# Block quantisation rewritten to round through float16 subnormals with 16-bit power-of-two scales

A Trainium2 kernel in raw Bass, reviewed for correctness before it was run.

## The reference

~~~python
import numpy as np
import jax
import jax.numpy as jnp
def _softmax(x, axis=-1):
    return jax.nn.softmax(x, axis=axis)
def _gelu(x):
    return jax.nn.gelu(x, approximate=True)
def _silu(x):
    return jax.nn.silu(x)
def _sigmoid(x):
    return jax.nn.sigmoid(x)
def _layernorm(x, axis=-1, eps=1e-05):
    m = jnp.mean(x, axis=axis, keepdims=True)
    v = jnp.var(x, axis=axis, keepdims=True)
    return (x - m) / jnp.sqrt(v + eps)
def _scatter_add(tgt, idx, src, axis=0):
    return tgt.at[idx].add(src)
def _segment_sum(src, seg, n):
    return jax.ops.segment_sum(src, seg, n)
kernel_name = 'mk_seq_postln_d1_jaxref_r4_80e6c5'
def setup_inputs(seed: int=0):
    np.random.seed(seed)
    _w = jnp.asarray
    def _L0_attn_setup():
        import jax, jax.numpy as jnp
        import numpy as np
        N_EMBD = 256
        N_HEAD = 16
        HEAD_SIZE = N_EMBD // N_HEAD
        B, T = (8, 1024)
        EPS = 0.001
        key = jax.random.key(seed)
        k1, k2, k3 = jax.random.split(key, 3)
        x = jax.random.normal(k1, (B, T, N_EMBD), dtype=jnp.float32)
        Wqkv = jax.random.normal(k2, (3 * N_EMBD, N_EMBD), dtype=jnp.float32) * 0.02
        bqkv = jnp.zeros((3 * N_EMBD,), dtype=jnp.float32)
        Wproj = jax.random.normal(k3, (N_EMBD, N_EMBD), dtype=jnp.float32) * 0.02
        bproj = jnp.zeros((N_EMBD,), dtype=jnp.float32)
        scale = jnp.asarray(1.0 / np.sqrt(HEAD_SIZE), dtype=jnp.float32)
        return {'x': x, 'Wqkv': Wqkv, 'bqkv': bqkv, 'Wproj': Wproj, 'bproj': bproj, 'scale': scale}
    _L0_attn_in = _L0_attn_setup()
    def _L0_ffn_setup():
        import jax, jax.numpy as jnp
        import numpy as np
        B, S, N_EMBD = (4, 1024, 256)
        HIDDEN = 4 * N_EMBD
        M_BITS_FC = 3
        M_BITS_PROJ = 3
        BLOCK_K = 32
        def block_quant(v, m_bits, bk):
            *lead, K = v.shape
            vb = v.reshape(*lead, K // bk, bk)
            amax = jnp.max(jnp.abs(vb), axis=-1, keepdims=True)
            tiny = jnp.asarray(2.0 ** (-126), v.dtype)
            e = jnp.floor(jnp.log2(jnp.maximum(amax, tiny)))
            scale = jnp.exp2(e - m_bits)
            q = jnp.round(vb / scale) * scale
            q = vb + jax.lax.stop_gradient(q - vb)
            return q.reshape(v.shape)
        def lowprec_linear(x, w, b, m_bits, bk):
            xq = block_quant(x, m_bits, bk)
            wq = block_quant(w, m_bits, bk)
            return jnp.einsum('bsk,nk->bsn', xq, wq) + b
        key = jax.random.key(seed)
        k0, k1, k2 = jax.random.split(key, 3)
        x = jax.random.normal(k0, (B, S, N_EMBD), jnp.float32)
        w_fc = jax.random.normal(k1, (HIDDEN, N_EMBD), jnp.float32) * (1.0 / np.sqrt(N_EMBD))
        b_fc = jnp.zeros((HIDDEN,), jnp.float32)
        w_proj = jax.random.normal(k2, (N_EMBD, HIDDEN), jnp.float32) * (1.0 / np.sqrt(HIDDEN))
        b_proj = jnp.zeros((N_EMBD,), jnp.float32)
        return {'x': x, 'w_fc': w_fc, 'b_fc': b_fc, 'w_proj': w_proj, 'b_proj': b_proj}
    _L0_ffn_in = _L0_ffn_setup()
    _d = {'L0_attn_x': _L0_attn_in['x'], 'L0_attn_Wqkv': _L0_attn_in['Wqkv'], 'L0_attn_bqkv': _L0_attn_in['bqkv'], 'L0_attn_Wproj': _L0_attn_in['Wproj'], 'L0_attn_bproj': _L0_attn_in['bproj'], 'L0_attn_scale': _L0_attn_in['scale'], 'L0_ffn_w_fc': _L0_ffn_in['w_fc'], 'L0_ffn_b_fc': _L0_ffn_in['b_fc'], 'L0_ffn_w_proj': _L0_ffn_in['w_proj'], 'L0_ffn_b_proj': _L0_ffn_in['b_proj']}
    _x0 = _d['L0_attn_x']
    _d['L0_attn_x'] = jax.random.normal(jax.random.fold_in(jax.random.key(seed), 1), (2, 2048, 256), dtype=_x0.dtype)
    del _x0
    return _d
def reference(L0_attn_x, L0_attn_Wqkv, L0_attn_bqkv, L0_attn_Wproj, L0_attn_bproj, L0_attn_scale, L0_ffn_w_fc, L0_ffn_b_fc, L0_ffn_w_proj, L0_ffn_b_proj):
    def _L0_attn_ref(x, Wqkv, bqkv, Wproj, bproj, scale):
        import jax, jax.numpy as jnp
        import numpy as np
        N_EMBD = 256
        N_HEAD = 16
        HEAD_SIZE = N_EMBD // N_HEAD
        B, T = (8, 1024)
        EPS = 0.001
        Bsz, Tlen, C = x.shape
        H, D = (N_HEAD, HEAD_SIZE)
        qkv = jnp.einsum('btc,ec->bte', x, Wqkv) + bqkv
        q, k, v = jnp.split(qkv, 3, axis=-1)
        q = q.reshape(Bsz, Tlen, H, D) * scale
        k = k.reshape(Bsz, Tlen, H, D) * scale
        v = v.reshape(Bsz, Tlen, H, D)
        q = jax.nn.elu(q) + 1.0
        k = jax.nn.elu(k) + 1.0
        kv = k * v
        k_cumsum = jnp.cumsum(k, axis=1)
        kv_cumsum = jnp.cumsum(kv, axis=1)
        denom = jnp.einsum('bthd,bthd->bth', q, k_cumsum)
        denom = jnp.clip(denom, EPS, None)[..., None]
        y = q * kv_cumsum / denom
        y = y.reshape(Bsz, Tlen, C)
        return jnp.einsum('btc,ec->bte', y, Wproj) + bproj
    def _L0_ffn_ref(x, w_fc, b_fc, w_proj, b_proj):
        import jax, jax.numpy as jnp
        import numpy as np
        B, S, N_EMBD = (4, 1024, 256)
        HIDDEN = 4 * N_EMBD
        M_BITS_FC = 3
        M_BITS_PROJ = 3
        BLOCK_K = 32
        def block_quant(v, m_bits, bk):
            *lead, K = v.shape
            vb = v.reshape(*lead, K // bk, bk)
            amax = jnp.max(jnp.abs(vb), axis=-1, keepdims=True)
            tiny = jnp.asarray(2.0 ** (-126), v.dtype)
            e = jnp.floor(jnp.log2(jnp.maximum(amax, tiny)))
            scale = jnp.exp2(e - m_bits)
            q = jnp.round(vb / scale) * scale
            q = vb + jax.lax.stop_gradient(q - vb)
            return q.reshape(v.shape)
        def lowprec_linear(x, w, b, m_bits, bk):
            xq = block_quant(x, m_bits, bk)
            wq = block_quant(w, m_bits, bk)
            return jnp.einsum('bsk,nk->bsn', xq, wq) + b
        h = lowprec_linear(x, w_fc, b_fc, M_BITS_FC, BLOCK_K)
        h = jax.nn.gelu(h, approximate=False)
        return lowprec_linear(h, w_proj, b_proj, M_BITS_PROJ, BLOCK_K)
    x = L0_attn_x
    x = _layernorm(x + _L0_attn_ref(x, L0_attn_Wqkv, L0_attn_bqkv, L0_attn_Wproj, L0_attn_bproj, L0_attn_scale), axis=-1)
    x = _layernorm(x + _L0_ffn_ref(x, L0_ffn_w_fc, L0_ffn_b_fc, L0_ffn_w_proj, L0_ffn_b_proj), axis=-1)
    return x
_drawn_inputs = setup_inputs
def setup_inputs(seed=0):
    import zlib
    import numpy as np
    out = dict(_drawn_inputs(seed))
    spreads = {'L0_attn_bqkv': (0.0, 0.1),
     'L0_attn_bproj': (0.0, 0.1),
     'L0_ffn_b_fc': (0.0, 0.1),
     'L0_ffn_b_proj': (0.0, 0.1)}
    factors = {'L0_attn_Wqkv': 4.485}
    for name, (base, spread) in spreads.items():
        noise = np.random.default_rng([zlib.crc32(name.encode()), seed]).standard_normal(out[name].shape)
        drawn = base * np.exp(spread * noise) if base else spread * noise
        out[name] = jnp.asarray(drawn.astype(out[name].dtype))
    for name, factor in factors.items():
        out[name] = (out[name] * factor).astype(out[name].dtype)
    return out
~~~

## The kernel before

This version passed the check below.

Parts that the change does not touch are left out, as marked.

~~~python
from contextlib import ExitStack
import concourse.bass as bass
from concourse import mybir
F32 = mybir.dt.float32
BF16 = mybir.dt.bfloat16
U32 = mybir.dt.uint32
ALU = mybir.AluOpType
ACT = mybir.ActivationFunctionType
AX_X = mybir.AxisListType.X
P = 128
HEADS = 16
LN_EPS = 1e-5
DEN_EPS = 1e-3
BLOCK_K = 32
MANTISSA = 3
EXPONENT_BITS = 0x7F800000
TINY = 2.0 ** -126
ROUNDER = 1.5 * 2.0 ** (23 - MANTISSA)
def wait(engine, sem, value):
    if isinstance(value, int) and value <= 0:
        return
    engine.wait_ge(sem, value)
def block_kernel(nc, x, Wqkv, bqkv, Wproj, bproj, scale, w_fc, b_fc, w_pr, b_pr, out):
    BATCH, T, C = x.shape
    HID = w_fc.shape[0]
    CC = C // P
    TILES = 4
    TOK = TILES * P
    ROUNDS = T // TOK
    CHUNKS = BATCH * ROUNDS
    E = 3 * C // P
    HC = HID // P
    HALF = HID // 2
    HD = C // HEADS
    HPC = P // HD
    XB = C // BLOCK_K
    HB = HID // BLOCK_K
    NB = (HID + 2 * C) // P
    WARM_UP = 20
    assert BATCH == 2 and CC == 2 and E == 6 and HALF == 512 and TOK == 512
    x_d = x.rearrange("b (r t p) c -> b r p t c", t=TILES, p=P)
    out_d = out.rearrange("b (r t p) c -> b r p t c", t=TILES, p=P)
    with ExitStack() as ctx:
        def sb(name, shape, dt=F32):
            return ctx.enter_context(nc.sbuf_tensor(name, shape, dt))
        def bank(name):
            return ctx.enter_context(nc.psum_tensor(name, [P, 512], F32))
        def sem(name):
            return ctx.enter_context(nc.semaphore(name))
        ident = sb("ident", [P, P])
        ident16 = sb("ident16", [P, P], BF16)
        headmask = sb("headmask", [P, HPC])
        ones_k = sb("ones_k", [P, P], BF16)
        minus_half = sb("minus_half", [P, TILES])
        Wqkv_sb = sb("Wqkv_sb", [P, E, C])
        WqkvT = sb("WqkvT", [P, CC, 3 * C])
        Wproj_sb = sb("Wproj_sb", [P, CC, C])
        WprojT = sb("WprojT", [P, CC, C])
        w_fcT = sb("w_fcT", [P, CC, HID], BF16)
        w_prT = sb("w_prT", [P, HC, C], BF16)
        w_amax = sb("w_amax", [P, 2, HC * XB])
        bqkv_sb = sb("bqkv_sb", [P, E])
        zbias = sb("zbias", [P, 4])
        zbias1 = sb("zbias1", [P, 4])
        zbias_neg = sb("zbias_neg", [P, 4])
        scale_sb = sb("scale_sb", [P, 1])
        b_cols = sb("b_cols", [P, NB])
        b_rest = sb("b_rest", [P, NB])
        b_part = sb("b_part", [P, 3, NB], BF16)
        bias_rows = sb("bias_rows", [P, HID + 2 * C], BF16)
        x_sb = sb("x_sb", [P, 2, TILES, C])
        xT = sb("xT", [P, CC, TOK])
        expz = sb("expz", [P, 2, CC, TOK])
        qf = sb("qf", [P, CC, TOK])
        kf = sb("kf", [P, CC, TOK])
        kv = sb("kv", [P, CC, TOK])
        ksum = sb("ksum", [P, BATCH, CC, TOK])
        kvsum = sb("kvsum", [P, BATCH, CC, TOK])
        qk = sb("qk", [P, CC, TOK])
        num = sb("num", [P, CC, TOK])
        y = sb("y", [P, CC, TOK])
        ones_row = sb("ones_row", [P, TOK])
        den = sb("den", [P, TILES * HEADS])
        rec = sb("rec", [P, TILES, HEADS])
        rec_wide = sb("rec_wide", [P, TILES, C])
        r1 = sb("r1", [P, TILES, C])
        stats1 = sb("stats1", [P, TILES, 6])
        mv1 = sb("mv1", [P, 4, TILES])
        negmean1 = sb("negmean1", [P, TILES])
        vareps1 = sb("vareps1", [P, TILES])
        rstd1 = sb("rstd1", [P, TILES])
        shift1 = sb("shift1", [P, TILES])
        x1 = sb("x1", [P, 2, TILES, C])
        x_amax = sb("x_amax", [P, TILES * XB])
        x_round = sb("x_round", [P, TILES * C])
        xq = sb("xq", [P, TILES, C], BF16)
        xqT = sb("xqT", [P, CC, TOK], BF16)
        h = sb("h", [P, TILES, HID])
        h_amax = sb("h_amax", [P, TILES, HB])
        h_round = sb("h_round", [P, 2, HID])
        hq = sb("hq", [P, TILES, HID], BF16)
        hT = sb("hT", [P, 2, HC, P], BF16)
        r2 = sb("r2", [P, TILES, C])
        w_fc_sb = h[:, 0:2].rearrange("p t n -> p (t n)").rearrange("p (e c) -> p e c", c=C)
        w_pr_sb = h[:, 2:4]
        w_round = h_round[:, :, :].rearrange("p t n -> p (t n)")
        w_q = [hq[:, 2 * n:2 * n + 2].rearrange("p t n -> p (t n)") for n in range(2)]
        stats2 = sb("stats2", [P, TILES, 6])
        mv2 = sb("mv2", [P, 4, TILES])
        negmean2 = sb("negmean2", [P, TILES])
        vareps2 = sb("vareps2", [P, TILES])
        rstd2 = sb("rstd2", [P, TILES])
        shift2 = sb("shift2", [P, TILES])
        o_sb = sb("o_sb", [P, TILES, C])
        abank = [bank(f"abank{i}") for i in range(2)]
        bbank = [bank(f"bbank{i}") for i in range(2)]
        hbank = [bank(f"hbank{i}") for i in range(2)]
        tbank = bank("tbank")
        dbank = bank("dbank")
        t16 = tbank[:, :].bitcast(BF16)
        down_ps = dbank[:, 0:C]
        den_ps = bbank[0][:, 0:TILES * HEADS]
        s_x = [sem(f"x_loaded{b}") for b in range(2)]
        s_wqk, s_wv, s_wproj, s_wfc, s_wpr = sem("wqk_loaded"), sem("wv_loaded"), sem("wproj_loaded"), sem("wfc_loaded"), sem("wpr_loaded")
        s_scale, s_bqkv, s_bias = sem("scale_loaded"), sem("bqkv_loaded"), sem("b_fc_loaded")
        s_out = sem("out_stored")
        s_ofree = sem("out_buffer_free")
        s_id = sem("ident_ready")
        s_half = sem("minus_half_ready")
        s_zb = sem("zbias_ready")
        s_wT_ps = sem("weights_transposed")
        s_wT = sem("weightsT_ready")
        s_w_amax, s_w_exp, s_w_magic, s_w_round, s_wq = sem("w_amax_done"), sem("w_exponent_done"), sem("w_rounder_ready"), sem("w_rounded"), sem("w_quantised")
        s_w16_ps, s_w16 = sem("wq_transposed"), sem("wqT_ready")
        s_rows0 = sem("bias_rows_zeroed")
        s_bsplit, s_brow = sem("biases_split"), sem("bias_rows_ready")
        s_masks = sem("masks_ready")
        s_xT_ps = sem("xT_in_psum")
        s_xT = sem("xT_ready")
        s_qkv = [sem(f"{a}_in_psum") for a in "qkv"]
        s_z = [sem(f"{a}_activated") for a in "qk"]
        s_relu = [sem(f"{a}_relu_ready") for a in "qk"]
        s_f = [sem(f"{a}_feature_ready") for a in "qk"]
        s_kv = sem("kv_ready")
        s_ksum = sem("k_summed")
        s_kvsum = sem("kv_summed")
        s_qk = sem("qk_ready")
        s_num = sem("num_ready")
        s_den_ps = sem("den_in_psum")
        s_den = sem("den_clipped")
        s_rec = sem("rec_ready")
        s_recw = sem("rec_wide_ready")
        s_recb = sem("rec_broadcast")
        s_y = sem("y_ready")
        s_proj = sem("proj_in_psum")
        s_r1 = sem("residual1_ready")
        s_st1 = sem("stats1_ready")
        s_mv1 = sem("mean_var1_ready")
        s_ve1 = sem("vareps1_ready")
        s_rs1 = sem("rstd1_ready")
        s_sh1 = sem("shift1_ready")
        s_x1 = sem("x1_ready")
        s_xamax, s_xexp, s_xmagic = sem("x_amax_done"), sem("x_exponent_done"), sem("x_rounder_ready")
        s_xround = sem("x_rounded")
        s_xq = sem("xq_ready")
        s_xqT_ps, s_xqT = sem("xqT_in_psum"), sem("xqT_ready")
        s_h_ps = sem("h_in_psum")
        s_h = sem("h_ready")
        s_hamax, s_hexp, s_hmagic = sem("h_amax_done"), sem("h_exponent_done"), sem("h_rounder_ready")
        s_hround = sem("h_rounded")
        s_hq = sem("hq_ready")
        s_hT_ps, s_hT = sem("hT_in_psum"), sem("hT_ready")
        s_down = sem("down_in_psum")
        s_r2 = sem("residual2_ready")
        s_st2 = sem("stats2_ready")
        s_mv2 = sem("mean_var2_ready")
        s_ve2 = sem("vareps2_ready")
        s_rs2 = sem("rstd2_ready")
        s_sh2 = sem("shift2_ready")
        s_o = sem("out_ready")
        s_o_last = sem("last_out_ready")
        block = ctx.enter_context(nc.Block())
        def run(engine, step):
            with engine.Fori(0, ROUNDS - 1) as i:
                step((2 * i + 2, 0), (2 * i + 1, 1), (2 * i, 0))
                step((2 * i + 3, 1), (2 * i + 2, 0), (2 * i + 1, 1))
        @block.sync
        def _(sp):
            Wqkv_d = Wqkv.rearrange("(e p) c -> p e c", p=P)
            sp.dma_start(x_sb[:, 0], x_d[0, 0]).then_inc(s_x[0], 16)
            sp.dma_start(Wqkv_sb[:, 0:4], Wqkv_d[:, 0:4]).then_inc(s_wqk, 16)
            sp.dma_start(Wqkv_sb[:, 4:6], Wqkv_d[:, 4:6]).then_inc(s_wv, 16)
            sp.dma_start(w_fc_sb, w_fc.rearrange("(e p) c -> p e c", p=P)).then_inc(s_wfc, 16)
            sp.dma_start(w_pr_sb, w_pr.rearrange("(e p) c -> p e c", p=P)).then_inc(s_wpr, 16)
            sp.dma_start(x_sb[:, 1], x_d[1, 0]).then_inc(s_x[1], 16)
            def load(S, b, R):
                wait(sp, s_r1, 2 * S - 2)
                sp.dma_start(x_sb[:, b], x_d[b, bass.ds(R, 1)].rearrange("o p t c -> (o p) t c")).then_inc(s_x[b], 16)
            def store(S, b, R):
                wait(sp, s_o, S + 1)
                sp.dma_start(out_d[b, bass.ds(R, 1)].rearrange("o p t c -> (o p) t c"), o_sb[:, :, :]).then_inc(s_out, 16)
                wait(sp, s_out, 16 * S + 16)
                sp.sem_inc(s_ofree, 1)
            sp.wait_ge(s_bsplit, 5)
            sp.wait_ge(s_rows0, 1)
            for r in range(3):
                sp.dma_start(bias_rows[r:r + 1, 0:HID], b_part[:, r, 0:HC]).then_inc(s_brow, 16)
                sp.dma_start(bias_rows[r:r + 1, HID:HID + C], b_part[:, r, HC:HC + CC]).then_inc(s_brow, 16)
                sp.dma_start(bias_rows[r:r + 1, HID + C:], b_part[:, r, HC + CC:]).then_inc(s_brow, 16)
            sp.sem_inc(s_ofree, 1)
            load(2, 0, 1)
            with sp.Fori(0, ROUNDS - 2) as i:
                load(2 * i + 3, 1, i + 1)
                store(2 * i, 0, i)
                load(2 * i + 4, 0, i + 2)
                store(2 * i + 1, 1, i)
            load(CHUNKS - 1, 1, ROUNDS - 1)
            for n in range(CHUNKS - 4, CHUNKS - 1):
                store(n, n % 2, n // 2)
            for t in range(TILES):
                sp.wait_ge(s_o_last, t + 1)
                sp.dma_start(out_d[1, ROUNDS - 1, :, t], o_sb[:, t]).then_inc(s_out, 16)
            sp.wait_ge(s_out, 16 * (CHUNKS - 1 + TILES))
        @block.gpsimd
        def _(pool):
            nc.gpsimd.memset(ident[:, :], 0.0).then_inc(s_id, 1)
            pool.wait_ge(s_id, 1)
            nc.gpsimd.affine_select(out=ident[:, :], in_=ident[:, :], compare_op=ALU.not_equal, fill=1.0, base=0,
                                    pattern=[[-1, P]], channel_multiplier=1).then_inc(s_id, 1)
            nc.gpsimd.memset(minus_half[:, :], -0.5).then_inc(s_half, 1)
            pool.wait_ge(s_half, 1)
            def q_times_ksum(n, b, c):
                wait(pool, s_f[0], 2 * n + c + 1)
                wait(pool, s_ksum, 2 * n + c + 1)
                nc.gpsimd.tensor_tensor(qk[:, c], qf[:, c], ksum[:, b, c], ALU.mult).then_inc(s_qk, 1)
            def q_times_kvsum(n, b, c):
                wait(pool, s_kvsum, 2 * n + c + 1)
                nc.gpsimd.tensor_tensor(num[:, c], qf[:, c], kvsum[:, b, c], ALU.mult).then_inc(s_num, 1)
            def scale_shift(S, vareps, rstd, negmean, shift, s_ve, s_rs, s_sh):
                wait(pool, s_ve, S + 1)
                nc.gpsimd.tensor_tensor(rstd[:, :], vareps[:, :], minus_half[:, :], ALU.pow).then_inc(s_rs, 1)
                wait(pool, s_rs, S + 1)
                nc.gpsimd.tensor_tensor(shift[:, :], negmean[:, :], rstd[:, :], ALU.mult).then_inc(s_sh, 1)
            def round_x(S, b):
                wait(pool, s_xmagic, S + 1)
                nc.gpsimd.tensor_tensor(x_round[:, :].rearrange("p (g j) -> p g j", j=BLOCK_K),
                                        x1[:, b].rearrange("p t (g j) -> p (t g) j", j=BLOCK_K),
                                        x_amax[:, :].unsqueeze(2).broadcast_to([P, TILES * XB, BLOCK_K]),
                                        ALU.add).then_inc(s_xround, 1)
            def round_h(S, t):
                wait(pool, s_hmagic, 4 * S + t + 1)
                if t >= 2:
                    wait(pool, s_hq, 4 * S + t - 1)
                nc.gpsimd.tensor_tensor(h_round[:, t % 2].rearrange("p (g j) -> p g j", j=BLOCK_K),
                                        h[:, t].rearrange("p (g j) -> p g j", j=BLOCK_K),
                                        h_amax[:, t].unsqueeze(2).broadcast_to([P, HB, BLOCK_K]),
                                        ALU.add).then_inc(s_hround, 1)
            def round_w(n):
                w = (w_fc_sb, w_pr_sb)[n].rearrange("p e (g j) -> p (e g) j", j=BLOCK_K)
                wait(pool, s_w_magic, n + 1)
                if n == 1:
                    pool.wait_ge(s_wq, 1)
                nc.gpsimd.tensor_tensor(w_round.rearrange("p (g j) -> p g j", j=BLOCK_K), w,
                                        w_amax[:, n].unsqueeze(2).broadcast_to([P, HC * XB, BLOCK_K]),
                                        ALU.add).then_inc(s_w_round, 1)
            def scale_shift_1(n):
                scale_shift(n, vareps1, rstd1, negmean1, shift1, s_ve1, s_rs1, s_sh1)
            def scale_shift_2(n):
                scale_shift(n, vareps2, rstd2, negmean2, shift2, s_ve2, s_rs2, s_sh2)
            round_w(0)
            q_times_ksum(0, 0, 0)
            q_times_ksum(0, 0, 1)
            q_times_kvsum(0, 0, 0)
            q_times_kvsum(0, 0, 1)
            round_w(1)
            scale_shift_1(0)
            round_x(0, 0)
            q_times_ksum(1, 1, 0)
            q_times_ksum(1, 1, 1)
            q_times_kvsum(1, 1, 0)
            q_times_kvsum(1, 1, 1)
            round_h(0, 0)
            round_h(0, 1)
            def step(A, B, C):
                n, b = C
                round_h(n, 2)
                n, b = B
                scale_shift_1(n)
                n, b = C
                round_h(n, 3)
                n, b = A
                q_times_ksum(n, b, 0)
                n, b = B
                round_x(n, b)
                n, b = A
                q_times_ksum(n, b, 1)
                q_times_kvsum(n, b, 0)
                n, b = C
                scale_shift_2(n)
                n, b = A
                q_times_kvsum(n, b, 1)
                n, b = B
                round_h(n, 0)
                round_h(n, 1)
            run(pool, step)
            scale_shift_1(7)
            round_h(6, 2)
            round_x(7, 1)
            round_h(6, 3)
            round_h(7, 0)
# ... lines 311 to 316 left out
        def _(act):
            act.dma_start(scale_sb[:, :], scale.rearrange("(o c) -> o c", o=1).broadcast_to([P, 1])).then_inc(s_scale, 16)
            with nc.allow_non_contiguous_dma(reason="768 biases, once"):
                act.dma_start(bqkv_sb[:, :], bqkv.rearrange("(e p) -> p e", p=P)).then_inc(s_bqkv, 16)
            act.dma_start(b_cols[:, HC:HC + CC], bproj.rearrange("(p j) -> p j", p=P)).then_inc(s_bias, 16)
            act.dma_start(b_cols[:, HC + CC:], b_pr.rearrange("(p j) -> p j", p=P)).then_inc(s_bias, 16)
            act.dma_start(b_cols[:, 0:HC], b_fc.rearrange("(p j) -> p j", p=P)).then_inc(s_bias, 16)
            act.dma_start(Wproj_sb[:, :, :], Wproj.rearrange("(e p) c -> p e c", p=P)).then_inc(s_wproj, 16)
            def copy_wqkT(c, ps):
# ... lines 326 to 346 left out
            def copy_xqT(S):
                wait(act, s_xqT_ps, S + 1)
                nc.scalar.copy(xqT[:, :, :].rearrange("p c n -> p (c n)").bitcast(U32), tbank[:, :].bitcast(U32)).then_inc(s_xqT, 1)
            def copy_hT(S, t):
                wait(act, s_hT_ps, 4 * S + t + 1)
                if t >= 2:
                    wait(act, s_down, 4 * S + t - 1)
                nc.scalar.copy(hT[:, t % 2].rearrange("p c n -> p (c n)").bitcast(U32), tbank[:, :].bitcast(U32)).then_inc(s_hT, 1)
            def widen_rec(S):
                wait(act, s_rec, S + 1)
                nc.scalar.copy(rec_wide[:, :, :].rearrange("p t (h d) -> p (t h) d", d=HD),
                               rec[:, :, :].rearrange("p t h -> p (t h)").unsqueeze(2).broadcast_to([P, TILES * HEADS, HD])).then_inc(s_recw, 1)
            def normalise(dst, r, rstd, shift, s_done):
                for t in range(TILES):
                    last = nc.scalar.activation(dst[:, t], r[:, t], ACT.Identity, bias=shift[:, t:t + 1], scale=rstd[:, t:t + 1])
                last.then_inc(s_done, 1)
            def norm_2_last(n):
# ... lines 364 to 378 left out
            def copy_w_fcT(half):
                act.wait_ge(s_w16_ps, half + 1)
                nc.scalar.copy(w_fcT[:, half].bitcast(U32), hbank[half][:, :].bitcast(U32)).then_inc(s_w16, 1)
            def copy_w_prT(half):
                act.wait_ge(s_w16_ps, half + 3)
                nc.scalar.copy(w_prT[:, half * 4:half * 4 + 4].rearrange("p c n -> p (c n)").bitcast(U32),
                               hbank[half][:, :].bitcast(U32)).then_inc(s_w16, 1)
            copy_wqkT(0, abank[0])
            copy_wqkT(1, abank[1])
# ... lines 388 to 459 left out
            gelu(6, 3, 0)
            gelu(6, 3, 1)
            copy_xqT(7)
            gelu(7, 0, 0)
            gelu(7, 0, 1)
            gelu(7, 1, 0)
            gelu(7, 1, 1)
            copy_hT(6, 2)
            gelu(7, 2, 0)
            gelu(7, 2, 1)
            copy_hT(6, 3)
            gelu(7, 3, 0)
            gelu(7, 3, 1)
            copy_hT(7, 0)
            norm_2(6)
            copy_hT(7, 1)
            copy_hT(7, 2)
            copy_hT(7, 3)
            norm_2_last(7)
        @block.vector
        def _(dve):
            nc.vector.memset(ones_row[:, :], 1.0)
            nc.vector.memset(ksum[:, :, :, TOK - 1:TOK], 0.0)
            nc.vector.memset(kvsum[:, :, :, TOK - 1:TOK], 0.0)
            nc.vector.memset(bias_rows[:, :].bitcast(U32), 0).then_inc(s_rows0, 1)
            nc.vector.memset(ones_k[:, :], 1.0).then_inc(s_masks, 1)
            dve.wait_ge(s_id, 2)
            nc.vector.tensor_copy(ident16[:, :], ident[:, :]).then_inc(s_masks, 1)
            nc.vector.reduce_sum(headmask[:, :], ident[:, :].rearrange("p (h d) -> p h d", d=HD), AX_X).then_inc(s_masks, 1)
            dve.wait_ge(s_scale, 16)
            dve.wait_ge(s_bqkv, 16)
            nc.vector.tensor_scalar(zbias[:, :], bqkv_sb[:, 0:4], scale_sb[:, 0:1], None, ALU.mult).then_inc(s_zb, 1)
            dve.wait_ge(s_zb, 1)
            nc.vector.tensor_scalar(zbias1[:, :], zbias[:, :], 1.0, None, ALU.add).then_inc(s_zb, 1)
            nc.vector.tensor_scalar(zbias_neg[:, :], zbias[:, :], -1.0, None, ALU.mult).then_inc(s_zb, 1)
            def split_biases():
                dve.wait_ge(s_bias, 48)
                src = b_cols
                for r in range(3):
                    nc.vector.tensor_copy(b_part[:, r], src[:, :]).then_inc(s_bsplit, 1)
                    if r < 2:
                        dve.wait_ge(s_bsplit, 2 * r + 1)
                        nc.vector.tensor_tensor(b_rest[:, :], src[:, :], b_part[:, r], ALU.subtract).then_inc(s_bsplit, 1)
                        dve.wait_ge(s_bsplit, 2 * r + 2)
                    src = b_rest
            def rounder(amax, s_amax, s_exp, s_magic, n):
                wait(dve, s_amax, n)
                nc.vector.tensor_scalar(amax.bitcast(U32), amax.bitcast(U32), EXPONENT_BITS, None,
                                        ALU.bitwise_and).then_inc(s_exp, 1)
                wait(dve, s_exp, n)
                nc.vector.tensor_scalar(amax, amax, TINY, ROUNDER, ALU.max, ALU.mult).then_inc(s_magic, 1)
            def w_exponents(n):
                w, w_sem = ((w_fc_sb, s_wfc), (w_pr_sb, s_wpr))[n]
                w = w.rearrange("p e (g j) -> p (e g) j", j=BLOCK_K)
                dve.wait_ge(w_sem, 16)
                nc.vector.tensor_reduce(w_amax[:, n], w, AX_X, ALU.max, apply_absolute_value=True).then_inc(s_w_amax, 1)
                rounder(w_amax[:, n], s_w_amax, s_w_exp, s_w_magic, n + 1)
            def quantise_w(n):
                dve.wait_ge(s_w_round, n + 1)
                nc.vector.tensor_tensor(w_q[n].rearrange("p (g j) -> p g j", j=BLOCK_K),
                                        w_round.rearrange("p (g j) -> p g j", j=BLOCK_K),
                                        w_amax[:, n].unsqueeze(2).broadcast_to([P, HC * XB, BLOCK_K]),
                                        ALU.subtract).then_inc(s_wq, 1)
            def feature(n, a, c, ps):
                dst = (qf, kf)[a]
                row = CC * a + c
                wait(dve, s_z[a], 2 * n + c + 1)
                if a == 0:
                    wait(dve, s_num, 2 * n + c - 1)
                nc.vector.scalar_tensor_tensor(dst[:, c], ps[:, :], zbias1[:, row:row + 1], expz[:, a, c], ALU.add, ALU.max).then_inc(s_f[a], 1)
            def multiply_kv(n, c, ps):
                wait(dve, s_kvsum, 2 * n + c - 1)
                wait(dve, s_qkv[2], 2 * n + c + 1)
                wait(dve, s_f[1], 2 * n + c + 1)
                nc.vector.scalar_tensor_tensor(kv[:, c], ps[:, :], bqkv_sb[:, 4 + c:5 + c], kf[:, c], ALU.add, ALU.mult).then_inc(s_kv, 1)
            def sum_k(n, b, c):
                wait(dve, s_f[1], 2 * n + c + 1)
                nc.vector.tensor_tensor_scan(ksum[:, b, c], ones_row[:, :], kf[:, c], ksum[:, b, c, TOK - 1:TOK],
                                             ALU.mult, ALU.add).then_inc(s_ksum, 1)
            def sum_kv(n, b, c):
                wait(dve, s_kv, 2 * n + c + 1)
                nc.vector.tensor_tensor_scan(kvsum[:, b, c], ones_row[:, :], kv[:, c], kvsum[:, b, c, TOK - 1:TOK],
                                             ALU.mult, ALU.add).then_inc(s_kvsum, 1)
            def denominator(S):
                wait(dve, s_den_ps, S + 1)
                nc.vector.tensor_scalar(den[:, :], den_ps, DEN_EPS, None, ALU.max).then_inc(s_den, 1)
                wait(dve, s_den, S + 1)
                nc.vector.reciprocal(rec[:, :, :].rearrange("p t h -> p (t h)"), den[:, :]).then_inc(s_rec, 1)
            def attention_out(n, c):
                wait(dve, s_recb, 2 * n + c + 1)
                wait(dve, s_num, 2 * n + c + 1)
                nc.vector.tensor_tensor(y[:, c], num[:, c], bbank[1 - c][:, :], ALU.mult).then_inc(s_y, 1)
            def residual_1(n, b, g):
                wait(dve, s_proj, 2 * n + g + 1)
                nc.vector.tensor_tensor(r1[:, 2 * g:2 * g + 2].rearrange("p t c -> p (t c)"), bbank[1 - g][:, :],
                                        x_sb[:, b, 2 * g:2 * g + 2].rearrange("p t c -> p (t c)"), ALU.add).then_inc(s_r1, 1)
            def mean_var(S, r, stats, mv, negmean, vareps, s_r, n_r, s_st, s_mv, s_ve):
                wait(dve, s_r, n_r)
                for t in range(TILES):
                    last = nc.vector.bn_stats(stats[:, t], r[:, t])
                last.then_inc(s_st, 1)
                wait(dve, s_st, S + 1)
                mean_e, m2_e, mean_o, m2_o = (stats[:, :, n] for n in (1, 2, 4, 5))
                nc.vector.tensor_tensor(mv[:, 0], mean_e, mean_o, ALU.add)
                nc.vector.tensor_tensor(mv[:, 1], mean_e, mean_o, ALU.subtract)
                nc.vector.scalar_tensor_tensor(mv[:, 2], m2_e, C * LN_EPS, m2_o, ALU.add, ALU.add).then_inc(s_mv, 1)
                wait(dve, s_mv, 2 * S + 1)
                nc.vector.tensor_scalar(negmean[:, :], mv[:, 0], -0.5, None, ALU.mult)
                nc.vector.scalar_tensor_tensor(mv[:, 3], mv[:, 1], 0.25, mv[:, 1], ALU.mult, ALU.mult).then_inc(s_mv, 1)
                wait(dve, s_mv, 2 * S + 2)
                nc.vector.scalar_tensor_tensor(vareps[:, :], mv[:, 2], 1.0 / C, mv[:, 3], ALU.mult, ALU.add).then_inc(s_ve, 1)
            def x_exponents(S, b):
                wait(dve, s_x1, S + 1)
                nc.vector.tensor_reduce(x_amax[:, :], x1[:, b].rearrange("p t (g j) -> p (t g) j", j=BLOCK_K), AX_X,
                                        ALU.max, apply_absolute_value=True).then_inc(s_xamax, 1)
                rounder(x_amax[:, :], s_xamax, s_xexp, s_xmagic, S + 1)
            def quantise_x(S):
                wait(dve, s_xround, S + 1)
                nc.vector.tensor_tensor(xq[:, :, :].rearrange("p t (g j) -> p (t g) j", j=BLOCK_K),
                                        x_round[:, :].rearrange("p (g j) -> p g j", j=BLOCK_K),
                                        x_amax[:, :].unsqueeze(2).broadcast_to([P, TILES * XB, BLOCK_K]),
                                        ALU.subtract).then_inc(s_xq, 1)
            def h_exponents(S, t):
                wait(dve, s_h, 8 * S + 2 * t + 2)
                nc.vector.tensor_reduce(h_amax[:, t], h[:, t].rearrange("p (g j) -> p g j", j=BLOCK_K), AX_X,
                                        ALU.max, apply_absolute_value=True).then_inc(s_hamax, 1)
                rounder(h_amax[:, t], s_hamax, s_hexp, s_hmagic, 4 * S + t + 1)
            def quantise_h(S, t):
                wait(dve, s_hround, 4 * S + t + 1)
                nc.vector.tensor_tensor(hq[:, t].rearrange("p (g j) -> p g j", j=BLOCK_K),
                                        h_round[:, t % 2].rearrange("p (g j) -> p g j", j=BLOCK_K),
                                        h_amax[:, t].unsqueeze(2).broadcast_to([P, HB, BLOCK_K]),
                                        ALU.subtract).then_inc(s_hq, 1)
            def residual_2(S, b, t):
                if isinstance(S, int) and t == 0:
                    wait(dve, s_o, S)
                wait(dve, s_down, 4 * S + t + 1)
                nc.vector.tensor_tensor(r2[:, t], down_ps, x1[:, b, t], ALU.add).then_inc(s_r2, 1)
            def mean_var_1(n):
                mean_var(n, r1, stats1, mv1, negmean1, vareps1, s_r1, 2 * n + 2, s_st1, s_mv1, s_ve1)
            def mean_var_2(n):
                mean_var(n, r2, stats2, mv2, negmean2, vareps2, s_r2, 4 * n + 4, s_st2, s_mv2, s_ve2)
            w_exponents(0)
            split_biases()
            feature(0, 1, 0, abank[0])
            feature(0, 1, 1, abank[1])
            sum_k(0, 0, 0)
            feature(0, 0, 0, abank[0])
            feature(0, 0, 1, abank[1])
            sum_k(0, 0, 1)
            quantise_w(0)
            multiply_kv(0, 0, abank[0])
            multiply_kv(0, 1, abank[1])
            sum_kv(0, 0, 0)
            denominator(0)
            sum_kv(0, 0, 1)
            attention_out(0, 0)
            attention_out(0, 1)
            feature(1, 1, 0, abank[0])
            w_exponents(1)
            feature(1, 0, 0, abank[0])
            multiply_kv(1, 0, abank[1])
            residual_1(0, 0, 0)
            residual_1(0, 0, 1)
            mean_var_1(0)
            quantise_w(1)
            x_exponents(0, 0)
            feature(1, 1, 1, abank[1])
            feature(1, 0, 1, abank[0])
            sum_k(1, 1, 0)
            sum_kv(1, 1, 0)
            quantise_x(0)
            sum_k(1, 1, 1)
            multiply_kv(1, 1, abank[1])
            denominator(1)
            sum_kv(1, 1, 1)
            h_exponents(0, 0)
            attention_out(1, 0)
# ... lines 638 to 723 left out
        def _(pe):
# ... lines 725 to 767 left out
            def project_out(n, g):
# ... lines 769 to 772 left out
                for t in (2 * g, 2 * g + 1):
                    dst = bbank[1 - g][:, (t % 2) * C:(t % 2 + 1) * C]
                    nc.tensor.matmul(dst, ones_k[:, :], bias_rows[:, HID:HID + C], start=True, stop=False)
                    for c in range(CC):
                        last = nc.tensor.matmul(dst, y[:, c, t * P:(t + 1) * P], WprojT[:, c], start=False, stop=(c == CC - 1))
                last.then_inc(s_proj, 1)
            def transpose_xq(n):
                wait(pe, s_xq, n + 1)
                for c in range(CC):
                    for t in range(TILES):
                        last = nc.tensor.transpose(t16[:, c * TOK + t * P:c * TOK + (t + 1) * P], xq[:, t, c * P:(c + 1) * P], ident16[:, :])
                last.then_inc(s_xqT_ps, 1)
            def up(n, t, half):
# ... lines 786 to 795 left out
            def transpose_hq(n, t):
                wait(pe, s_hq, 4 * n + t + 1)
                for c in range(HC):
                    last = nc.tensor.transpose(t16[:, c * P:(c + 1) * P], hq[:, t, c * P:(c + 1) * P], ident16[:, :])
                last.then_inc(s_hT_ps, 1)
            def down(n, t):
                nc.tensor.matmul(down_ps, ones_k[:, :], bias_rows[:, HID + C:], start=True, stop=False)
                wait(pe, s_hT, 4 * n + t + 1)
                for c in range(HC):
                    last = nc.tensor.matmul(down_ps, hT[:, t % 2, c], w_prT[:, c], start=False, stop=(c == HC - 1))
                last.then_inc(s_down, 1)
            def transpose_wproj():
# ... lines 808 to 812 left out
            def transpose_w_fc(c):
                pe.wait_ge(s_masks, 3)
                pe.wait_ge(s_wq, 1)
                ps = hbank[c][:, :].bitcast(BF16)
                for e in range(HC):
                    last = nc.tensor.transpose(ps[:, e * P:(e + 1) * P], w_q[0][:, e * C + c * P:e * C + (c + 1) * P], ident16[:, :])
                last.then_inc(s_w16_ps, 1)
            def transpose_w_pr(half):
                pe.wait_ge(s_wq, 2)
                ps = hbank[half][:, :].bitcast(BF16)
                for n in range(4):
                    for e in range(CC):
                        hc = half * 4 + n
                        last = nc.tensor.transpose(ps[:, n * C + e * P:n * C + (e + 1) * P], w_q[1][:, e * HID + hc * P:e * HID + (hc + 1) * P], ident16[:, :])
                last.then_inc(s_w16_ps, 1)
            transpose_wqk(0, abank[0])
# ... lines 829 to 1038 left out
_INS = ['L0_attn_x', 'L0_attn_Wqkv', 'L0_attn_bqkv', 'L0_attn_Wproj', 'L0_attn_bproj', 'L0_attn_scale',
        'L0_ffn_w_fc', 'L0_ffn_b_fc', 'L0_ffn_w_proj', 'L0_ffn_b_proj']
def kernel(**inputs):
    import numpy as _np
    import concourse.bacc as _bacc
    from concourse import mybir as _mybir
    from concourse.bass_utils import run_bass_kernel_spmd as _run
    nc = _bacc.Bacc("TRN2", target_bir_lowering=False, num_devices=1)
    arrays, args = {}, []
    for name in _INS:
# ... lines 1049 to 1052 left out
        args.append(nc.dram_tensor(f"in_{name}_dram", a.shape, _mybir.dt.from_np(a.dtype), kind="ExternalInput").ap())
    shape = inputs['L0_attn_x'].shape
    args.append(nc.dram_tensor("out_dram", shape, _mybir.dt.float32, kind="ExternalOutput").ap())
    block_kernel(nc, *args)
    r = _run(nc, [arrays], core_ids=[0])
    return r.results[0]["out_dram"]
~~~

## The change

The three block quantisers (weights, x1, h) stop rounding by adding and subtracting a large fp32 constant. VectorE extracts each block's power of two as bf16 bits and derives a reciprocal scale by integer arithmetic on those bits. GpSimd multiplies by that scale into a float16 tile, whose fixed subnormal step of 2^-24 does the rounding. VectorE then multiplies the float16 integers by the power of two, with every operand 16-bit and an innermost pair so that its faster packed mode can apply. The constant factor left in the activations is cancelled by folding 2^42 into the weights' powers.

~~~diff
--- before.py
+++ after.py
@@ -2,9 +2,11 @@
 import concourse.bass as bass
 from concourse import mybir
 F32 = mybir.dt.float32
 BF16 = mybir.dt.bfloat16
+F16 = mybir.dt.float16
 U32 = mybir.dt.uint32
+U16 = mybir.dt.uint16
 ALU = mybir.AluOpType
 ACT = mybir.ActivationFunctionType
 AX_X = mybir.AxisListType.X
 P = 128
@@ -12,11 +14,13 @@
 LN_EPS = 1e-5
 DEN_EPS = 1e-3
 BLOCK_K = 32
 MANTISSA = 3
-EXPONENT_BITS = 0x7F800000
-TINY = 2.0 ** -126
-ROUNDER = 1.5 * 2.0 ** (23 - MANTISSA)
+EXPONENT_BITS = 0x7F80
+F16_STEP = 2.0 ** -24
+PRODUCT_STEP = (2.0 ** -MANTISSA / F16_STEP) ** 2
+BIAS = 127
+TO_GRID = (2 * BIAS + MANTISSA - 24) << 7
 def wait(engine, sem, value):
     if isinstance(value, int) and value <= 0:
         return
     engine.wait_ge(sem, value)
@@ -58,8 +62,10 @@
         WprojT = sb("WprojT", [P, CC, C])
         w_fcT = sb("w_fcT", [P, CC, HID], BF16)
         w_prT = sb("w_prT", [P, HC, C], BF16)
         w_amax = sb("w_amax", [P, 2, HC * XB])
+        w_inv = sb("w_inv", [P, 2, HC * XB], BF16)
+        w_pow = sb("w_pow", [P, 2, HC * XB, 2], BF16)
         bqkv_sb = sb("bqkv_sb", [P, E])
         zbias = sb("zbias", [P, 4])
         zbias1 = sb("zbias1", [P, 4])
         zbias_neg = sb("zbias_neg", [P, 4])
@@ -91,14 +97,18 @@
         rstd1 = sb("rstd1", [P, TILES])
         shift1 = sb("shift1", [P, TILES])
         x1 = sb("x1", [P, 2, TILES, C])
         x_amax = sb("x_amax", [P, TILES * XB])
-        x_round = sb("x_round", [P, TILES * C])
+        x_inv = sb("x_inv", [P, TILES * XB], BF16)
+        x_pow = sb("x_pow", [P, TILES * XB, 2], BF16)
+        x_round = sb("x_round", [P, TILES * C], F16)
         xq = sb("xq", [P, TILES, C], BF16)
         xqT = sb("xqT", [P, CC, TOK], BF16)
         h = sb("h", [P, TILES, HID])
         h_amax = sb("h_amax", [P, TILES, HB])
-        h_round = sb("h_round", [P, 2, HID])
+        h_inv = sb("h_inv", [P, TILES, HB], BF16)
+        h_pow = sb("h_pow", [P, TILES, HB, 2], BF16)
+        h_round = sb("h_round", [P, 2, HID], F16)
         hq = sb("hq", [P, TILES, HID], BF16)
         hT = sb("hT", [P, 2, HC, P], BF16)
         r2 = sb("r2", [P, TILES, C])
         w_fc_sb = h[:, 0:2].rearrange("p t n -> p (t n)").rearrange("p (e c) -> p e c", c=C)
@@ -129,9 +139,10 @@
         s_half = sem("minus_half_ready")
         s_zb = sem("zbias_ready")
         s_wT_ps = sem("weights_transposed")
         s_wT = sem("weightsT_ready")
-        s_w_amax, s_w_exp, s_w_magic, s_w_round, s_wq = sem("w_amax_done"), sem("w_exponent_done"), sem("w_rounder_ready"), sem("w_rounded"), sem("w_quantised")
+        s_w_amax, s_w_exp, s_w_inv, s_w_round, s_wq = sem("w_amax_done"), sem("w_exponent_done"), sem("w_grid_ready"), sem("w_rounded"), sem("w_quantised")
+        s_w_pow = sem("w_power_ready")
         s_w16_ps, s_w16 = sem("wq_transposed"), sem("wqT_ready")
         s_rows0 = sem("bias_rows_zeroed")
         s_bsplit, s_brow = sem("biases_split"), sem("bias_rows_ready")
         s_masks = sem("masks_ready")
@@ -159,15 +170,15 @@
         s_ve1 = sem("vareps1_ready")
         s_rs1 = sem("rstd1_ready")
         s_sh1 = sem("shift1_ready")
         s_x1 = sem("x1_ready")
-        s_xamax, s_xexp, s_xmagic = sem("x_amax_done"), sem("x_exponent_done"), sem("x_rounder_ready")
+        s_xamax, s_xexp, s_xinv = sem("x_amax_done"), sem("x_exponent_done"), sem("x_grid_ready")
         s_xround = sem("x_rounded")
         s_xq = sem("xq_ready")
         s_xqT_ps, s_xqT = sem("xqT_in_psum"), sem("xqT_ready")
         s_h_ps = sem("h_in_psum")
         s_h = sem("h_ready")
-        s_hamax, s_hexp, s_hmagic = sem("h_amax_done"), sem("h_exponent_done"), sem("h_rounder_ready")
+        s_hamax, s_hexp, s_hinv = sem("h_amax_done"), sem("h_exponent_done"), sem("h_grid_ready")
         s_hround = sem("h_rounded")
         s_hq = sem("hq_ready")
         s_hT_ps, s_hT = sem("hT_in_psum"), sem("hT_ready")
         s_down = sem("down_in_psum")
@@ -241,29 +252,29 @@
                 nc.gpsimd.tensor_tensor(rstd[:, :], vareps[:, :], minus_half[:, :], ALU.pow).then_inc(s_rs, 1)
                 wait(pool, s_rs, S + 1)
                 nc.gpsimd.tensor_tensor(shift[:, :], negmean[:, :], rstd[:, :], ALU.mult).then_inc(s_sh, 1)
             def round_x(S, b):
-                wait(pool, s_xmagic, S + 1)
+                wait(pool, s_xinv, S + 1)
                 nc.gpsimd.tensor_tensor(x_round[:, :].rearrange("p (g j) -> p g j", j=BLOCK_K),
                                         x1[:, b].rearrange("p t (g j) -> p (t g) j", j=BLOCK_K),
-                                        x_amax[:, :].unsqueeze(2).broadcast_to([P, TILES * XB, BLOCK_K]),
-                                        ALU.add).then_inc(s_xround, 1)
+                                        x_inv[:, :].unsqueeze(2).broadcast_to([P, TILES * XB, BLOCK_K]),
+                                        ALU.mult).then_inc(s_xround, 1)
             def round_h(S, t):
-                wait(pool, s_hmagic, 4 * S + t + 1)
+                wait(pool, s_hinv, 4 * S + t + 1)
                 if t >= 2:
                     wait(pool, s_hq, 4 * S + t - 1)
                 nc.gpsimd.tensor_tensor(h_round[:, t % 2].rearrange("p (g j) -> p g j", j=BLOCK_K),
                                         h[:, t].rearrange("p (g j) -> p g j", j=BLOCK_K),
-                                        h_amax[:, t].unsqueeze(2).broadcast_to([P, HB, BLOCK_K]),
-                                        ALU.add).then_inc(s_hround, 1)
+                                        h_inv[:, t].unsqueeze(2).broadcast_to([P, HB, BLOCK_K]),
+                                        ALU.mult).then_inc(s_hround, 1)
             def round_w(n):
                 w = (w_fc_sb, w_pr_sb)[n].rearrange("p e (g j) -> p (e g) j", j=BLOCK_K)
-                wait(pool, s_w_magic, n + 1)
+                wait(pool, s_w_inv, n + 1)
                 if n == 1:
                     pool.wait_ge(s_wq, 1)
                 nc.gpsimd.tensor_tensor(w_round.rearrange("p (g j) -> p g j", j=BLOCK_K), w,
-                                        w_amax[:, n].unsqueeze(2).broadcast_to([P, HC * XB, BLOCK_K]),
-                                        ALU.add).then_inc(s_w_round, 1)
+                                        w_inv[:, n].unsqueeze(2).broadcast_to([P, HC * XB, BLOCK_K]),
+                                        ALU.mult).then_inc(s_w_round, 1)
             def scale_shift_1(n):
                 scale_shift(n, vareps1, rstd1, negmean1, shift1, s_ve1, s_rs1, s_sh1)
             def scale_shift_2(n):
                 scale_shift(n, vareps2, rstd2, negmean2, shift2, s_ve2, s_rs2, s_sh2)
@@ -501,26 +512,32 @@
                         dve.wait_ge(s_bsplit, 2 * r + 1)
                         nc.vector.tensor_tensor(b_rest[:, :], src[:, :], b_part[:, r], ALU.subtract).then_inc(s_bsplit, 1)
                         dve.wait_ge(s_bsplit, 2 * r + 2)
                     src = b_rest
-            def rounder(amax, s_amax, s_exp, s_magic, n):
+            def powers(amax, pow2, inv, groups, s_amax, s_pow, s_inv, n):
+                top = amax.bitcast(U16).rearrange("p (g o) -> p g o", o=2)[:, :, 1:2]
                 wait(dve, s_amax, n)
-                nc.vector.tensor_scalar(amax.bitcast(U32), amax.bitcast(U32), EXPONENT_BITS, None,
-                                        ALU.bitwise_and).then_inc(s_exp, 1)
-                wait(dve, s_exp, n)
-                nc.vector.tensor_scalar(amax, amax, TINY, ROUNDER, ALU.max, ALU.mult).then_inc(s_magic, 1)
+                nc.vector.tensor_scalar(pow2.bitcast(U16), top.broadcast_to([P, groups, 2]), EXPONENT_BITS, None,
+                                        ALU.bitwise_and).then_inc(s_pow, 1)
+                wait(dve, s_pow, n)
+                nc.vector.tensor_scalar(inv.bitcast(U16), pow2.bitcast(U16)[:, :, 0], -1.0, float(TO_GRID),
+                                        ALU.mult, ALU.add).then_inc(s_inv, 1)
+            def times_power(dst, src, pow2, groups):
+                pairs = BLOCK_K // 2
+                return nc.vector.tensor_tensor(dst.rearrange("p (g j o) -> p g j o", j=pairs, o=2),
+                                               src.rearrange("p (g j o) -> p g j o", j=pairs, o=2),
+                                               pow2.unsqueeze(2).broadcast_to([P, groups, pairs, 2]), ALU.mult)
             def w_exponents(n):
                 w, w_sem = ((w_fc_sb, s_wfc), (w_pr_sb, s_wpr))[n]
                 w = w.rearrange("p e (g j) -> p (e g) j", j=BLOCK_K)
                 dve.wait_ge(w_sem, 16)
                 nc.vector.tensor_reduce(w_amax[:, n], w, AX_X, ALU.max, apply_absolute_value=True).then_inc(s_w_amax, 1)
-                rounder(w_amax[:, n], s_w_amax, s_w_exp, s_w_magic, n + 1)
+                powers(w_amax[:, n], w_pow[:, n], w_inv[:, n], HC * XB, s_w_amax, s_w_exp, s_w_inv, n + 1)
+                nc.vector.tensor_scalar(w_pow[:, n], w_pow[:, n], PRODUCT_STEP, None, ALU.mult).then_inc(s_w_pow, 1)
             def quantise_w(n):
                 dve.wait_ge(s_w_round, n + 1)
-                nc.vector.tensor_tensor(w_q[n].rearrange("p (g j) -> p g j", j=BLOCK_K),
-                                        w_round.rearrange("p (g j) -> p g j", j=BLOCK_K),
-                                        w_amax[:, n].unsqueeze(2).broadcast_to([P, HC * XB, BLOCK_K]),
-                                        ALU.subtract).then_inc(s_wq, 1)
+                dve.wait_ge(s_w_pow, n + 1)
+                times_power(w_q[n], w_round, w_pow[:, n], HC * XB).then_inc(s_wq, 1)
             def feature(n, a, c, ps):
                 dst = (qf, kf)[a]
                 row = CC * a + c
                 wait(dve, s_z[a], 2 * n + c + 1)
@@ -571,26 +588,20 @@
             def x_exponents(S, b):
                 wait(dve, s_x1, S + 1)
                 nc.vector.tensor_reduce(x_amax[:, :], x1[:, b].rearrange("p t (g j) -> p (t g) j", j=BLOCK_K), AX_X,
                                         ALU.max, apply_absolute_value=True).then_inc(s_xamax, 1)
-                rounder(x_amax[:, :], s_xamax, s_xexp, s_xmagic, S + 1)
+                powers(x_amax[:, :], x_pow[:, :, :], x_inv[:, :], TILES * XB, s_xamax, s_xexp, s_xinv, S + 1)
             def quantise_x(S):
                 wait(dve, s_xround, S + 1)
-                nc.vector.tensor_tensor(xq[:, :, :].rearrange("p t (g j) -> p (t g) j", j=BLOCK_K),
-                                        x_round[:, :].rearrange("p (g j) -> p g j", j=BLOCK_K),
-                                        x_amax[:, :].unsqueeze(2).broadcast_to([P, TILES * XB, BLOCK_K]),
-                                        ALU.subtract).then_inc(s_xq, 1)
+                times_power(xq[:, :, :].rearrange("p t c -> p (t c)"), x_round[:, :], x_pow[:, :, :], TILES * XB).then_inc(s_xq, 1)
             def h_exponents(S, t):
                 wait(dve, s_h, 8 * S + 2 * t + 2)
                 nc.vector.tensor_reduce(h_amax[:, t], h[:, t].rearrange("p (g j) -> p g j", j=BLOCK_K), AX_X,
                                         ALU.max, apply_absolute_value=True).then_inc(s_hamax, 1)
-                rounder(h_amax[:, t], s_hamax, s_hexp, s_hmagic, 4 * S + t + 1)
+                powers(h_amax[:, t], h_pow[:, t], h_inv[:, t], HB, s_hamax, s_hexp, s_hinv, 4 * S + t + 1)
             def quantise_h(S, t):
                 wait(dve, s_hround, 4 * S + t + 1)
-                nc.vector.tensor_tensor(hq[:, t].rearrange("p (g j) -> p g j", j=BLOCK_K),
-                                        h_round[:, t % 2].rearrange("p (g j) -> p g j", j=BLOCK_K),
-                                        h_amax[:, t].unsqueeze(2).broadcast_to([P, HB, BLOCK_K]),
-                                        ALU.subtract).then_inc(s_hq, 1)
+                times_power(hq[:, t], h_round[:, t % 2], h_pow[:, t], HB).then_inc(s_hq, 1)
             def residual_2(S, b, t):
                 if isinstance(S, int) and t == 0:
                     wait(dve, s_o, S)
                 wait(dve, s_down, 4 * S + t + 1)
~~~

## The check

The check is the build for the chip, then a run in the instruction-level simulator with its race detector on. The run must end, and the outputs must be finite and agree with the reference within bounds. The ways it can end:

A. it passes
B. a data race: two accesses to the same memory (SBUF, PSUM or DRAM) that nothing orders, a PSUM bank conflict among them
C. a semaphore race: a wait that different increments can meet, or an increment or clear that is not ordered with a wait and can change what the wait sees
D. deadlock or hang: instructions wait on each other for ever, whether the build finds the cycle, the simulator stops, or the run times out
E. NaN or inf turns up in an output or on the way
F. wrong values: finite, but they differ from the reference by more than the check allows
G. a read of memory that was never written or still holds another tile's data, or an access out of bounds
H. the build refuses the kernel: no space, an operand or instruction that the hardware rules do not allow, or a check of the builder such as low-precision accumulation
I. the chip stops the program with an error

## The review, before the run

**Scale algebra.** Let E be the biased exponent of a block's amax and e = E − 127.
- `TO_GRID` is (254 + 3 − 24) << 7 = 233·128 = 29824, so `inv` has bits (233 − E) << 7, which is 2^(−21−e).
- The reference step 2^(e−3) times `inv` is exactly 2^-24, the float16 subnormal step. Since |x| < 2^(e+1), the product is at most 2^-20, well below 2^-14, so the spacing is uniform.
- The fp32 product is exact. The single rounding is the float16 write, nearest-even like `jnp.round`.
- `xq` and `hq` hold r·2^(e−24). Weights hold r·2^(e−24+42). A product is r·r'·2^(e+e'−6), which equals the reference, so the unscaled `bias_rows` still add correctly.
- r is at most 16 in magnitude and fits bf16. A zero block gives E = 0, `inv` = 2^106 and result 0, with no inf.

**Bit operations.** `top` selects the high half of each little-endian fp32 word. The mask 0x7F80 keeps the exponent only. `-1.0 * bits + 29824` is exact, since integers below 2^24 are exact in the fp32 ALU, and it is non-negative for every E that occurs.

**Shapes.**
- Groups are 64, 32 and 32, times 32 elements: 2048, 1024 and 1024, matching `w_round`, `x_round` and `h_round[:, t % 2]`.
- `times_power` uses three free dimensions (g, j, o), and the broadcast `pow2` has steps 2, 0, 1. The Trainium skill's DVE scalar-operand page gives the tensor-tensor layout three 3-D patterns, so this fits exactly.
- Both halves of `pow2` are written by the broadcast, so nothing is read unwritten.
- SBUF use falls, because the rounding tiles halve.

**Semaphores.**
- `s_w_exp`, `s_xexp` and `s_hexp` get one increment per call, and `powers` waits for the same n.
- `s_w_inv`, `s_xinv` and `s_hinv` replace the former ready semaphores one for one.
- `s_w_pow` gets one increment per `w_exponents`. `quantise_w` waits for n + 1, which orders its read of the rescaled `w_pow`.

**Reuse.**
- `x_inv` and `h_inv` are read by GpSimd. VectorE waits for `s_xround` or `s_hround` in the matching quantise call before the next trip overwrites them, the order `x_amax` and `h_amax` needed before.
- `x_pow` and `h_pow` are private to VectorE and are rewritten later in the trip than the old amax was.
- `w_round` still aliases `h_round`. `round_w(1)` waits for `s_wq`, and `round_h(0, 0)` waits for an increment issued after `quantise_w(1)`.
- `h_round` slots keep `wait(pool, s_hq, 4 * S + t - 1)`.

**Least trusted place.** In `w_exponents`, the in-place `tensor_scalar(w_pow[:, n], w_pow[:, n], PRODUCT_STEP, ...)` follows directly after the instruction that reads `pow2.bitcast(U16)[:, :, 0]` into `inv`. No wait on `s_w_inv` separates them.
- The read-after-write on `w_pow` is covered by the `s_w_exp` wait inside `powers`.
- What remains is a write after a read on one in-order engine. The earlier read stream runs ahead of the later write, so values are right.
- Only a detector that refuses same-engine write-after-read without a semaphore would object. The earlier code gives no uncovered adjacent pair to settle this.

**Other doubts.**
- The method depends on float16 subnormals surviving the GpSimd write and the VectorE read. A flush to zero would make the feed-forward output almost only bias. An ordinary IEEE conversion preserves them.
- Mixed dtypes: fp32 with bf16 into fp32 is already used on VectorE in `split_biases`. On GpSimd, fp32 with bf16 into float16 is new. Elementwise arithmetic there is fp32, so it should build.
- The uint16 `bitwise_and` with an integer immediate follows the former uint32 form.

A left-out line that names a removed semaphore would break the build, and no sign of that appears.

Chances: A 0.68, B 0.13, C 0.01, D 0.01, E 0.01, F 0.07, G 0.01, H 0.07, I 0.01.

Forecast: A.

## The result

The version failed with a data race.

~~~text
RaceCondition: Single-core race (core 0)
WRITE(w_pow) without proper synchronization with prior op READ(w_pow) which is DVE instruction #13, but this WRITE is only synchronized with DVE instructions through #12.
Prior Instruction I-747 : DVE TensorScalarPtr wait:S[w_exponent_done]>=1 out=[dt.uint16@w_inv_set:[[128, 128], [1, 64]]] in=[dt.uint16@w_pow_set:[[256, 128], [2, 64]], -1, 29824] op0=AluOpType.mult reverse0=False op1=AluOpType.add reverse1=False apply_transpose=False is_tensor_scalar_addr=False is_scalar_tensor_tensor=False is_tensor_tensor_scan=False negate_second_output=False  update:S[w_grid_ready]++1
Current Instruction I-748 : DVE TensorScalarPtr out=[dt.bfloat16@w_pow_set:[[256, 128], [1, 128]]] in=[dt.bfloat16@w_pow_set:[[256, 128], [1, 128]], 4398046511104] op0=AluOpType.mult reverse0=False op1=AluOpType.bypass reverse1=False apply_transpose=False is_tensor_scalar_addr=False is_scalar_tensor_tensor=False is_tensor_tensor_scan=False negate_second_output=False  update:S[w_power_ready]++1
~~~

## The repair

A later version passed the same check. Against the failing version:

~~~diff
--- before.py
+++ after.py
@@ -526,18 +526,19 @@
                 return nc.vector.tensor_tensor(dst.rearrange("p (g j o) -> p g j o", j=pairs, o=2),
                                                src.rearrange("p (g j o) -> p g j o", j=pairs, o=2),
                                                pow2.unsqueeze(2).broadcast_to([P, groups, pairs, 2]), ALU.mult)
             def w_exponents(n):
                 w, w_sem = ((w_fc_sb, s_wfc), (w_pr_sb, s_wpr))[n]
                 w = w.rearrange("p e (g j) -> p (e g) j", j=BLOCK_K)
                 dve.wait_ge(w_sem, 16)
                 nc.vector.tensor_reduce(w_amax[:, n], w, AX_X, ALU.max, apply_absolute_value=True).then_inc(s_w_amax, 1)
                 powers(w_amax[:, n], w_pow[:, n], w_inv[:, n], HC * XB, s_w_amax, s_w_exp, s_w_inv, n + 1)
+                dve.wait_ge(s_w_inv, n + 1)
                 nc.vector.tensor_scalar(w_pow[:, n], w_pow[:, n], PRODUCT_STEP, None, ALU.mult).then_inc(s_w_pow, 1)
             def quantise_w(n):
                 dve.wait_ge(s_w_round, n + 1)
                 dve.wait_ge(s_w_pow, n + 1)
                 times_power(w_q[n], w_round, w_pow[:, n], HC * XB).then_inc(s_wq, 1)
             def feature(n, a, c, ps):
                 dst = (qf, kf)[a]
                 row = CC * a + c
                 wait(dve, s_z[a], 2 * n + c + 1)
~~~

## Why

The fault is in `w_exponents`, at the join between the helper `powers` and the line added after it. Within one call, three VectorE instructions touch `w_pow[:, n]` in code order:

1. The `bitwise_and` in `powers` writes it and increments `s_w_exp`.
2. After `wait(dve, s_pow, n)`, the `-1.0`, `float(TO_GRID)` instruction reads its even elements into `w_inv` and increments `s_w_inv`.
3. `nc.vector.tensor_scalar(w_pow[:, n], w_pow[:, n], PRODUCT_STEP, None, ALU.mult)` reads and overwrites it in place.

Nothing on VectorE waits between the second and the third. The last wait is the one on `s_w_exp`, and it covers only the first.

The tool's numbers agree with a count of the printed code. VectorE issues five memsets, the `ident16` copy, the `headmask` reduction and three bias instructions, which makes ten. `w_exponents(0)` then adds the `tensor_reduce` as #11, the mask as #12 and the `w_inv` instruction as #13. The in-place multiply is the next one.

The message calls the unordered access `READ(w_pow) which is DVE instruction #13` and says the write is `only synchronized with DVE instructions through #12`. The immediate 4398046511104 in the current instruction is 2^42, which is `PRODUCT_STEP`. So the pair is a write after a read on one engine, in the call with n = 0. The read after write on `w_pow` is covered, because #12 is the writer and it has been waited for.

The detector does not take issue order on VectorE as proof that an earlier read has finished. It wants a wait that covers the reader, or an explicit drain.

The repair adds one line, `dve.wait_ge(s_w_inv, n + 1)`, before the multiply. `s_w_inv` is incremented once per call by exactly the instruction that does the read, so the value n + 1 is reached only when that read of call n has completed. It puts a real wait between the two accesses, so it cures the ordering rather than hiding it from the check. The same increment already releases `round_w` on GpSimd; a second waiter on a count that only rises does no harm. The other lines of that diff are context.

`x_exponents` and `h_exponents` need no such line, because there nothing overwrites the power after `powers`. On later trips `powers` first waits for the `tensor_reduce` issued after the previous use of `x_pow` or `h_pow`, and that covers the earlier reads.

Because the repaired version differs only by this wait and passes, the rest of the rewrite also stands under this check: the float16 subnormal rounding, the 16-bit exponent arithmetic, the mixed dtypes and the 2^42 folded into the weights.

The evidence does not show what values the failing version would have produced. The call with n = 1 has the same unordered pair, but no run shows a report for it.

## On a chip

Nothing shown settles it. The Trainium skill's page on VectorE perf modes reports stale data on trn2 only for a same-engine read after a write, and this pair is a write after a read, where the earlier instruction's reads are issued first, so harm looks unlikely. If the write did land first, the arithmetic in the code says `w_inv` would be 2^42 too small and those weight blocks would round to zero (not run).

## The review in hindsight

The review picked out the exact pair as its least trusted place and described it correctly, then forecast A and gave B 0.13. It argued: "What remains is a write after a read on one in-order engine. The earlier read stream runs ahead of the later write, so values are right." No run shows that to be false, but the check includes a race detector, so being right by engine order does not close the question. The review named such a detector as the remaining doubt; the step that went wrong is how that doubt was weighed.

The review then set the doubt aside with "The earlier code gives no uncovered adjacent pair to settle this." The absence of uncovered pairs in a version that had passed was a hint that such pairs need cover.

The printed code had a stronger one. `multiply_kv` begins with `wait(dve, s_kvsum, 2 * n + c - 1)`. VectorE's own `sum_kv` produces that count, and it equals the increment made when `sum_kv(n-1, c)` finished reading `kv[:, c]`. In the printed lines only VectorE reads or writes `kv`, so that wait protects a same-engine write after a read. The kernel already paid for this hazard, and the new line did not.

## What to carry to other kernels

When an instruction is added that overwrites a buffer in place, list every earlier reader of that buffer, those on the same engine included, and find the wait that covers each. A wait on the producer's semaphore covers the read after write but not a reader issued after that wait. Helpers deserve care: `powers` ended with a read that nothing in the caller had waited for. Under this race detector, program order between compute instructions on VectorE, ScalarE or GpSimd does not stand in for a completion wait.
